# A change to a kernel

A Trainium2 kernel in raw Bass. Each change is traced through the code before it is run; then its result is given, and at the end why.

## The inputs

The reference program's inputs, by name, type and shape:

~~~text
L0_attn_hidden_states: float32 [1, 2048, 1024]
L0_attn_wq: float32 [1024, 1024]
L0_attn_bq: float32 [1024]
L0_attn_wk: float32 [1024, 1024]
L0_attn_bk: float32 [1024]
L0_attn_wv: float32 [1024, 1024]
L0_attn_bv: float32 [1024]
L0_attn_wl: float32 [1024, 1024]
L0_attn_bl: float32 [1024]
L0_ffn_w1: float32 [2752, 1024]
L0_ffn_w2: float32 [2752, 1024]
L0_ffn_w3: float32 [1024, 2752]
~~~

## The kernel

This version passes the check below. Parts that the changes do not touch are left out, as marked.

~~~python
from contextlib import ExitStack
import numpy as np
import concourse.bass as bass
from concourse import mybir
F32 = mybir.dt.float32
F16 = mybir.dt.float16
I32 = mybir.dt.int32
I8 = mybir.dt.int8
ALU = mybir.AluOpType
ACT = mybir.ActivationFunctionType
AX = mybir.AxisListType
P = 128
QUAD = 32
BANK = 512
# ... lines 15 to 18 left out
BLOCK = 64
# ... lines 20 to 26 left out
def strict_compare(bound):
# ... lines 28 to 30 left out
    for k in range(2000):
# ... lines 32 to 34 left out
        if best is None or off < best[0]:
# ... lines 36 to 46 left out
class Count:
    def __init__(self, sem):
        self.sem, self.base, self.off = sem, 0, 0
    def at(self, base):
        self.base, self.off = base, 0
    def mark(self, ins):
        self.off += 1
        return ins.then_inc(self.sem, 1)
    def wait(self, eng):
        eng.wait_ge(self.sem, self.base + self.off)
def layer(nc, x, wq, bq, wk, bk, wv, bv, w1, w2, w3, out):
    TOK, E = x.shape[-2:]
    FF = w1.shape[0]
    HD = QUAD
    HEADS = E // HD
    C = E // P
    T = TOK // P
    SB = TOK // BANK
    ST_BLOCK = BANK // P
    FT = FF // P
    REST = FF - FT * P
    NB = E // BLOCK
    HALVES = E // BANK
    GROUP = 2
# ... lines 71 to 74 left out
    with ExitStack() as whole:
        def sem(name):
            return whole.enter_context(nc.semaphore(name))
        def keep(name, shape, dt=F32):
            return whole.enter_context(nc.sbuf_tensor(name, shape, dt))
        bank = whole.enter_context(nc.psum_tensor("bank", [P, 8, BANK], F32))
# ... lines 81 to 96 left out
        row_max = keep("row_max", [P, QUAD])
        row_sum = keep("row_sum", [P, QUAD])
        inv_sum = keep("inv_sum", [P, QUAD])
# ... lines 100 to 124 left out
def attention(nc, g):
    C, T, E, NB, FT, REST, HEADS, HD, ST_BLOCK = (g[k] for k in "C T E NB FT REST HEADS HD ST_BLOCK".split())
    bank, ident, sem = g["bank"], g["ident"], g["sem"]
# ... lines 128 to 136 left out
    with ExitStack() as mine:
        def sb(name, shape, dt=F32):
            return mine.enter_context(nc.sbuf_tensor(name, shape, dt))
        wT_hi = sb("wT_hi", [P, 3, C, E], F16)
        wT_lo = sb("wT_lo", [P, 3, C, E], F16)
        lo_sum = sb("lo_sum", [P, 2])
        def words(par, m):
            return w12T[:, par, m].rearrange("p i c s -> p (i c s)").bitcast(F32)
        GROUPS = 6
        scales = sb("scales", [P, 2, GROUPS])
# ... lines 147 to 150 left out
        bias = sb("bias", [P, 3, E])
        x_nat = sb("x_nat", [P, 2, E])
        xT_hi = sb("xT_hi", [P, 2, C, P], F16)
        xT_lo = sb("xT_lo", [P, 2, C, P], F16)
        qT = sb("qT", [P, QUAD // 2, HEADS, 2])
# ... lines 156 to 181 left out
        held = sem("held")
# ... lines 183 to 186 left out
        def moments(dve, rows, part, mv, ve, ready, scale=1.0):
            for h in range(2):
                last = nc.vector.bn_stats(part[:, h], rows[:, h * BANK:(h + 1) * BANK])
            seq.mark(last)
            seq.wait(dve)
            dve.sem_inc(held, 1)
            seq.mark(nc.vector.bn_aggr(mv[:], part[:].rearrange("p h s -> p (h s)")))
# ... lines 194 to 205 left out
        def turn(rows, done, to=TURN):
            for h in range(2):
                for c in range(4 * h, 4 * h + 4):
                    last = nc.tensor.transpose(bank[:, to + h, (c % 4) * P:(c % 4 + 1) * P], rows[:, c * P:(c + 1) * P], ident[:])
                last.then_inc(done, 1)
        def split_hi(act, n, hi, turned, hi_done, at=TURN):
            for h in range(2):
                act.wait_ge(turned, 2 * n + h + 1)
                nc.scalar.activation(hi[:, 4 * h:4 * h + 4].rearrange("p c s -> p (c s)"), bank[:, at + h],
                                     ACT.Copy, scale=X_SCALE).then_inc(hi_done, 1)
# ... lines 216 to 221 left out
        SLOTS = 3
        PAIRS = C // 2
# ... lines 224 to 228 left out
        LO_SQUARES = 6
        TOPS = 7
        X_TURN = GROUPS * PAIRS % SLOTS * 2
        def pair_of(n):
            g, i = divmod(n, PAIRS)
            m, half = divmod(g, 2)
            return g, m, (slice(None), m, slice(2 * i, 2 * i + 2), slice(half * BANK, half * BANK + BANK))
        def pair_banks(n):
            return bank[:, n % SLOTS * 2:n % SLOTS * 2 + 2]
        with (nc.sbuf_tensor("w_raw1", [P, C, E], F32) as w_raw1, nc.sbuf_tensor("w_raw2", [P, C - 2, E], F32) as w_raw2,
# ... lines 239 to 249 left out
            def wait_part(eng, g, j):
                eng.wait_ge(w_in[g // 2][g % 2 * GROUP_PARTS + j], 16 if g < 4 else 16 * (P // QUAD))
            @block.sync
            def _(sp):
# ... lines 254 to 257 left out
                by_dim = w_qkv[2].rearrange("(h t a) e -> t a h e", h=HEADS, a=P // QUAD)
                for k in range(LOADS):
                    for a in (0, 2, 1, 3):
                        sp.dma_start(raw_rows(2, k)[a * QUAD:(a + 1) * QUAD], by_dim[k, a]).then_inc(w_in[2][k], 16)
# ... lines 262 to 264 left out
                for m in (2, 0, 1):
                    to = bias[:, m] if m < 2 else qT[:].rearrange("p t h u -> p (t h u)")
                    sp.dma_start(to, b_qkv[m].rearrange("(o n) -> o n", o=1).to_broadcast([P, E])).then_inc(bias_in[m // 2], 16)
            @block.gpsimd
            def _(pool):
# ... lines 270 to 281 left out
                nc.gpsimd.tensor_copy(bias[:, 2].rearrange("p (d h) -> p h d", h=HEADS),
                                      qT[:].rearrange("p t h u -> p (t h u)").rearrange("p (h d) -> p h d", d=HD)).then_inc(bias_turned, 1)
# ... lines 284 to 340 left out
            def _(act):
# ... lines 342 to 348 left out
                for n in range(GROUPS * PAIRS):
# ... lines 350 to 356 left out
                    nc.scalar.activation(wT_hi[dst], pair_banks(n), ACT.Copy, scale=w_scale[:, g:g + 1]).then_inc(w_hi_done, 1)
                split_hi(act, 0, xT_hi[:, 0], x_turned, x_hi_done, X_TURN)
            @block.tensor
            def _(pe):
                def square_lo(n):
                    _, m, (_, _, cs, cols) = pair_of(n)
                    for c in range(cs.start, cs.stop):
                        for at in range(cols.start, cols.stop, P):
                            lo = wT_lo[:, m, c, at:at + P]
                            end = n == GROUPS * PAIRS - 1 and c + 1 == cs.stop and at + P == cols.stop
                            done = nc.tensor.matmul(bank[:, LO_SQUARES, 0:P], lo, lo, start=n == 0 and c == 0 and at == 0, stop=end)
                    if n == GROUPS * PAIRS - 1:
                        done.then_inc(lo_looked, 1)
# ... lines 370 to 377 left out
                for n in range(GROUPS * PAIRS):
# ... lines 379 to 382 left out
                    for c in range(2):
                        for j in range(GROUP_PARTS):
                            if i == 0 and c == 0:
                                wait_part(pe, g, j)
                            last = nc.tensor.transpose(pair_banks(n)[:, c, j * P:(j + 1) * P],
                                                       raw_rows(m, g % 2 * GROUP_PARTS + j)[:, (2 * i + c) * P:(2 * i + c + 1) * P], ident[:])
                    last.then_inc(w_turned, 1)
# ... lines 390 to 393 left out
                    if n == 1:
                        spread_row(0)
                    if i == 3 and g + 1 < GROUPS:
                        turn_top(g + 1)
                    if i == 0 and g > 0:
                        spread_row(g)
                pe.wait_ge(w_lo_done, GROUPS * PAIRS - SLOTS + 1)
                pe.wait_ge(normed, 1)
                turn(x_nat[:, 0], x_turned, X_TURN)
                for n in range(GROUPS * PAIRS - SLOTS, GROUPS * PAIRS):
                    pe.wait_ge(w_lo_done, n + 1)
                    square_lo(n)
                pe.wait_ge(lo_sum_ready, 1)
                nc.tensor.matmul(bank[0:1, TOPS, 0:1], lo_sum[:, 0:1], ones[:, 0:1], start=True, stop=True).then_inc(lo_added, 1)
        qkv = sb("qkv", [P, E])
        codes2 = sb("codes2", [P, E])
        x_res = sb("x_res", [P, E])
        x2_hi = sb("x2_hi", [P, C, P], F16)
        x2_lo = sb("x2_lo", [P, C, P], F16)
        x2_half = sb("x2_half", [P, E], F16)
# ... lines 414 to 438 stand in the diff
        res_done = sem("res_done")
        x1_out = sem("x1_out")
        var2_ready = sem("var2_ready")
        rstd2_ready = sem("rstd2_ready")
        normed2 = sem("normed2")
        x2_turned = sem("x2_turned")
        x2_hi_done = sem("x2_hi_done")
        x2_lo_done = sem("x2_lo_done")
        x2_out = sem("x2_out")
        ff_in = [sem("ff_in0"), sem("ff_in1")]
        absmax_done = sem("absmax_done")
        code_in = [sem(f"code_in{v}") for v in range(EARLY)]
        first_inv = sem("first_inv")
        first_divided = sem("first_divided")
        level_sign = sem("level_sign")
        level_ready = sem("level_ready")
        level_added = sem("level_added")
        codes = [words(0, 0), words(0, 1), codes2[:]]
        ratio, level = words(1, 0), words(1, 1)
        STEP_LEVELS = 3
# ... lines 459 to 463 left out
        scores = mixing.rearrange("p (t h) -> p t h", h=HEADS)
        context = mixing.rearrange("p (t d) -> p t d", d=HD)
        last_mixing = bank[:, 6:8].rearrange("p b n -> p (b n)")
        def scores_of(n):
            return last_mixing.rearrange("p (t h) -> p t h", h=HEADS) if isinstance(n, int) and n == T else scores
        def context_of(n):
            return last_mixing.rearrange("p (t d) -> p t d", d=HD) if isinstance(n, int) and n == T else context
        quadrants = [slice(a * QUAD, (a + 1) * QUAD) for a in range(P // QUAD)]
        HALF = QUAD // 2
        LOOP = (T - 4) // 2
        MARKS = 8
        MIX_FROM = 40
# ... lines 476 to 479 left out
        def first_steps(step):
            step(0, 0, None, attend=False, end=False)
            step(1, 1, None, end=False)
        def middle_steps(eng, step, feed):
            with eng.Fori(0, LOOP) as it:
                for u in range(2):
                    step(it * 2 + 2 + u, u, it)
            last_steps(step, feed)
        def last_steps(step, feed):
            step(T - 2, 0, None, ahead=feed)
# ... lines 490 to 497 left out
        FIRST_LOOKS = 4
        assert 3 * (FT + 1) == 3 * FIRST_LOOKS + 9 * LOOP and REST
        def looks(n, u, it):
            if it is not None:
                places = [u * IN_LOOP[0] + k for k in range(IN_LOOP[u])]
                return [(it * 3 + (2 * FIRST_LOOKS + q) // 3, (2 * FIRST_LOOKS + q) % 3, it * 9 + 2 * FIRST_LOOKS + q, P, q % 2,
                         it * (5, 4)[q % 2] + FIRST_LOOKS + q // 2 + 1, 1 + (q == 0)) for q in places]
            if n < 2:
                return [(j // 3, j % 3, j, P, j % 2, j // 2 + 1, 1) for j in range(FIRST_LOOKS * n, FIRST_LOOKS * (n + 1))]
            first = 2 * FIRST_LOOKS + 9 * LOOP
            return [(j // 3, j % 3, j, P if j < 3 * FT else REST, (j + 1 - first) % 2,
                     (5, 4)[(j + 1 - first) % 2] * LOOP + FIRST_LOOKS + (j - first) // 2 + 1, 1)
                    for j in range(first, first + FIRST_LOOKS)] if n == T - 2 else []
        def turn_high2(eng, n):
            eng.wait_ge(x2_out, 32 * (n + 1))
            eng.wait_ge(x2_hi_done, n + 1)
            eng.sem_inc(held, 1)
            eng.dma_start_transpose(x2_hi[:], x2_half[:]).then_inc(x2_turned, 16)
        def turn_low2(eng, n):
            eng.wait_ge(x2_lo_done, n + 1)
            eng.sem_inc(held, 1)
            eng.dma_start_transpose(x2_lo[:], x2_low).then_inc(x2_turned, 16)
        def store_x2(eng, n):
            eng.wait_ge(x2_turned, 32 * (n + 1))
            eng.sem_inc(held, 1)
            for dram, part in ((x2_hi_dram, x2_hi), (x2_lo_dram, x2_lo)):
                eng.dma_start(dram[bass.ds(n * P, P), :], part[:].rearrange("p c s -> p (c s)")).then_inc(x2_out, 16)
        def sync(sp, feed):
            def load_ff(tile, m, j, rows, slot, times, behind):
                first = tile * P
                sp.wait_ge(absmax_done, j + behind)
                if m == 2:
                    sp.sem_inc(held, 1)
                if m < 2:
                    sp.dma_start(ff_raw[0:rows, slot], (w1, w2)[m][bass.ds(first, rows), :]).then_inc(ff_in[slot], 16)
                else:
                    sp.dma_start(ff_raw[:, slot, 0:C * rows].rearrange("p (t h) -> p t h", t=C),
                                 w3.rearrange("(t p) h -> p t h", p=P)[:, :, bass.ds(first, rows)]).then_inc(ff_in[slot], 16)
            def step(n, u, it, project=True, normalize=True, attend=True, end=True, feed=None, ahead=None):
                todo = looks(n, u, it)
                for look in todo[:2]:
                    load_ff(*look)
                if end:
# ... lines 541 to 543 left out
                if normalize and not (it is None and n + 2 >= T):
                    sp.wait_ge(x_turned, 2 * n + 2)
                    load_x(sp, n + 2, u)
                if feed:
                    sp.wait_ge(projected, 6 * n + 2)
# ... lines 549 to 554 left out
                if end:
                    sp.wait_ge(x2_turned, 32 * (n - 1))
                    sp.sem_inc(held, 1)
                for look in todo[4:]:
                    load_ff(*look)
                if end and attend:
                    load_res(sp, n - 1)
                if feed:
                    store_x2(sp, n - 2)
                    sp.wait_ge(projected, 6 * n + 4)
                    next(feed)
                if it is None and n == 0:
# ... lines 567 to 571 left out
            def tail(feed):
                sp.wait_ge(projected, 6 * T)
# ... lines 574 to 579 left out
                sp.sem_inc(held, 1)
# ... lines 581 to 586 left out
            sp.sem_inc(x2_out, 32)
# ... lines 588 to 590 left out
        def gpsimd(pool, feed):
            def step(n, u, it, project=True, normalize=True, attend=True, end=True, feed=None, ahead=None):
                if feed:
                    next(feed)
                if end:
# ... lines 596 to 598 left out
                if end:
                    inv_std2(n - 2)
                if attend:
# ... lines 602 to 604 left out
                if end:
                    low2(n - 2)
                if attend:
# ... lines 608 to 610 left out
                if attend:
# ... lines 612 to 614 left out
                if ahead:
                    next(ahead)
# ... lines 617 to 629 left out
                        pool.wait_ge(level_added, adds_before(at))
                    nc.gpsimd.tensor_tensor(codes[v], codes[v], level, ALU.add).then_inc(level_added, 1)
            def residual(n):
                pool.wait_ge(ctx_ready, n + 1)
                pool.wait_ge(res_in, 16 * (n + 1))
                rows = x_res[:].rearrange("p (h u d) -> p h u d", u=2, d=HD)
                nc.gpsimd.tensor_tensor(rows, rows, flipped[:].rearrange("p (h d u) -> p h u d", d=HD, u=2), ALU.add).then_inc(res_done, 1)
            def inv_std2(n):
                pool.wait_ge(var2_ready, n + 1)
                nc.gpsimd.tensor_tensor(rstd2[:], var_eps2[:], power[:, 0:1], ALU.pow).then_inc(rstd2_ready, 1)
            def low2(n):
                pool.wait_ge(x2_hi_done, n + 1)
                nc.gpsimd.tensor_tensor(x2_low, x_res[:], x2_half[:], ALU.subtract).then_inc(x2_lo_done, 1)
            def tail(feed):
                residual(T - 2)
                next(feed)
                inv_std2(T - 2)
                next(feed)
                low2(T - 2)
                next(feed)
                residual(T - 1)
# ... lines 651 to 657 stand in the diff
                i = 2 * m + h
                cols = slice(h * BANK, (h + 1) * BANK)
                if m > 0 and h == 0:
                    dve.wait_ge((None, q_ready, k_ready)[m], n + 1)
                if m == 0 and h == 0 and not (it is None and n == 0):
                    dve.wait_ge(v_ready, n)
                dve.wait_ge(projected, 6 * n + i + 1)
                nc.vector.scalar_tensor_tensor(qkv[:, cols], bank[:, (6 * u + i) % PROJ_RING], un_scale[:, i:i + 1],
                                               bias[:, m, cols], ALU.mult, ALU.add).then_inc(evacuated, 1)
            def look_at(tile, m, j, rows, slot, times, behind):
                dve.wait_ge(ff_in[slot], 16 * times)
                if m < 2:
                    part, blocks = slice(0, rows), NB
                else:
                    part, blocks = slice(0, P), C * rows // BLOCK
                if rows == P:
                    to = absmax[:].rearrange("p t m b -> p (t m b)")[:, bass.ds(j * NB, NB)]
                else:
                    to = absmax[part, tile, m, 0:NB] if m < 2 else absmax[:, tile, m, 0::P // rows]
                nc.vector.tensor_reduce(to, ff_raw[part, slot, 0:blocks * BLOCK].rearrange("p (b e) -> p b e", e=BLOCK),
                                        AX.X, ALU.max, apply_absolute_value=True).then_inc(absmax_done, 1)
            def step(n, u, it, project=True, normalize=True, attend=True, end=True, feed=None, ahead=None):
                todo = looks(n, u, it)
# ... lines 681 to 683 left out
                if it is not None:
                    seq.at(before_loop + it * (2 * MARKS) + u * MARKS)
                if attend:
                    evacuate(n - 1, 1 - u, it, 2, 1)
# ... lines 688 to 691 left out
                if normalize:
                    norm_stats(dve, n + 1, 1 - u, (n + 1) // 2 + 1 if it is None else it + 2 + u)
                if end:
                    moments2(n - 2)
                if normalize and not attend:
                    norm_apply(dve, n + 1, 1 - u)
                    look()
                if project:
                    evacuate(n, u, it, 0, 0)
                if attend:
                    center(n, 0)
                if feed:
                    next(feed)
                if normalize and attend:
                    norm_apply(dve, n + 1, 1 - u)
                look()
                if attend:
                    flip_probs(n, 0, end)
                if end:
                    norm2(n - 2)
                if attend:
                    center(n, 1)
                if project:
                    evacuate(n, u, it, 0, 1)
                if feed:
                    next(feed)
                if normalize:
                    split_lo(dve, n + 1, xT_lo[:, 1 - u], xT_hi[:, 1 - u], x_hi_done, x_lo_done)
                if attend:
# ... lines 721 to 728 stand in the diff
                    next(feed)
                if attend:
                    sum_rows()
                look()
                if project:
                    evacuate(n, u, it, 1, 0)
                look()
                if ahead:
                    dve.wait_ge(absmax_done, 3 * FT + 3 + 2)
                    next(ahead)
                if attend:
                    weigh(n - 1, 0)
                if project:
                    evacuate(n, u, it, 1, 1)
                    dve.wait_ge(evacuated, 6 * n + 4)
                    nc.vector.transpose(kT[:].rearrange("p t h u -> p h t u"),
                                        qkv[:].rearrange("p (h d) -> p h d", d=HD)).then_inc(k_ready, 1)
                if project:
                    evacuate(n, u, it, 2, 0)
                if feed:
                    next(feed)
                if attend:
# ... lines 751 to 753 left out
                if it is None and n == 0:
                    invert_first()
                if ahead:
                    next(ahead)
                if it is not None:
# ... lines 759 to 767 left out
            def weigh(n, half):
                part = slice(half * HALF, (half + 1) * HALF)
                dve.wait_ge(context_done, 2 * n + half + 1)
                seq.wait(dve)
                nc.vector.tensor_tensor(probs[:].rearrange("p t h -> p (t h)").rearrange("p (d t u) -> p t d u", t=QUAD, u=2)[:, part],
                                        context_of(n + 1 if isinstance(n, int) else n)[:, part].rearrange("p t (d u) -> p t d u", u=2),
                                        inv_sum[:, part].unsqueeze(2).unsqueeze(3).to_broadcast([P, HALF, HD // 2, 2]),
                                        ALU.mult).then_inc(ctx_read, 1)
            def flip_context(n):
                dve.wait_ge(ctx_read, 2 * n + 2)
                nc.vector.transpose(flipped[:].rearrange("p (h d u) -> p d h u", d=HD, u=2),
                                    probs[:].rearrange("p t h -> p (t h)").rearrange("p (d t u) -> p d u t", t=QUAD, u=2)).then_inc(ctx_ready, 1)
            def turn_v(n):
                dve.wait_ge(evacuated, 6 * n)
                nc.vector.transpose(vT[:].rearrange("p t d u -> p d t u"),
                                    qkv[:].rearrange("p (d h) -> p d h", h=HEADS)).then_inc(v_ready, 1)
# ... lines 784 to 786 left out
            def center(n, half):
                part = slice(half * HALF, (half + 1) * HALF)
                dve.wait_ge(scores_done, 2 * n + half - 1)
                seq.mark(nc.vector.tensor_reduce(row_max[:, part], scores_of(n)[:, part], AX.X, ALU.max))
                seq.wait(dve)
                nc.vector.tensor_tensor(probs[:, part], scores_of(n)[:, part], row_max[:, part].unsqueeze(2).to_broadcast([P, HALF, HEADS]),
                                        ALU.subtract).then_inc(centered, 1)
# ... lines 794 to 798 left out
            def flip_probs(n, half, end):
                part = slice(half * HALF, (half + 1) * HALF)
                dve.wait_ge(exp_done, 2 * n + half - 1)
                if end and half == 0:
                    dve.wait_ge(res_done, n - 1)
                nc.vector.transpose(flipped[:].rearrange("p (t h) -> p t h", h=HEADS)[:, part], probs[:, part]).then_inc(p_ready, 1)
# ... lines 805 to 816 left out
                next(feed)
                center(T, 1)
                next(feed)
                flip_probs(T, 1, True)
                sum_rows()
                next(feed)
                weigh(T - 1, 0)
                next(feed)
                weigh(T - 1, 1)
                flip_context(T - 1)
                next(feed)
                moments2(T - 1)
                next(feed)
                norm2(T - 1)
                next(feed)
            before_loop = GROUPS * 4 + 3 + 2 + 6
            dve.sem_inc(absmax_done, 2)
            dve.wait_ge(consts_set, 6 + LEVELS)
            seq.at(GROUPS * 4 + 3)
            dve.wait_ge(bias_in[0], 32)
# ... lines 837 to 853 stand in the diff
                    split_hi(act, n + 1, xT_hi[:, 1 - u], x_turned, x_hi_done)
                if attend:
                    exponential(n, 1)
                if end:
# ... lines 858 to 877 stand in the diff
                if k == 0:
                    act.wait_ge(first_divided, v + 1)
                if adds_before(at) > 0:
                    act.wait_ge(level_added, adds_before(at))
                nc.scalar.activation(level, ratio, ACT.Sign, scale=COMPARE[k][0], bias=compare_bias[:, k:k + 1]).then_inc(level_sign, 1)
                act.wait_ge(level_sign, at + 1)
                nc.scalar.activation(codes[v] if k == 0 else level, level, ACT.Copy, scale=HALF_STEP[k]).then_inc(level_ready, 1)
            def exponential(n, half):
# ... lines 886 to 903 stand in the diff
                    act.wait_ge(x2_turned, 32 * n)
                nc.scalar.activation(x2_half[:], x_res[:], ACT.Copy).then_inc(x2_hi_done, 1)
            def tail(feed):
# ... lines 907 to 923 stand in the diff
                        next(halfway)
                    to = bank[:, (6 * u + i) % PROJ_RING]
                    cols = slice(h * BANK, (h + 1) * BANK)
                    if not (it is None and n == 0 and i < PROJ_RING):
                        pe.wait_ge(evacuated, 6 * n + i + 1 - PROJ_RING)
                    passes = []
                    for c in range(C):
                        passes.append((xT_hi[:, u, c], wT_hi[:, m, c, cols]))
                        if with_lo:
                            passes.append((xT_hi[:, u, c], wT_lo[:, m, c, cols]))
                        passes.append((xT_lo[:, u, c], wT_hi[:, m, c, cols]))
                    for j, (x, w) in enumerate(passes):
# ... lines 936 to 961 stand in the diff
                for t in range(first, last):
# ... lines 963 to 973 stand in the diff
                for t in range(first, last):
                    half = t // HALF
# ... lines 976 to 991 stand in the diff
                step(n, u, it, with_lo=True, **parts)
            def whole_program(step):
                feed = feed_program(pe)
                first_steps(step)
                middle_steps(pe, step, feed)
                tail(feed)
                for _ in feed:
                    pass
            pe.wait_ge(lo_known, 1)
            has_lo = pe.value_load(lo_sum[0:1, 1:2].bitcast(I32))
            with pe.If(has_lo == 0):
                whole_program(step)
            with pe.Else():
                whole_program(step_with_lo)
        shared = {"ff_raw": ff_raw, "x1_out": x1_out, "x2_out": x2_out, "projected": projected, "evacuated": evacuated, "ctx_read": ctx_read,
                  "x2_turned": x2_turned, "x2_hi_done": x2_hi_done, "x2_lo_done": x2_lo_done, "x2_half": x2_half, "x2_low": x2_low,
                  "x_nat": x_nat, "codes": codes, "level_added": level_added}
        return sync, gpsimd, vector, scalar, tensor, shared
def feed_forward(nc, g):
    C, T, E, NB, FT, REST, SB, HALVES, GROUP, ST_BLOCK = (g[k] for k in "C T E NB FT REST SB HALVES GROUP ST_BLOCK".split())
    bank, ident, sem = g["bank"], g["ident"], g["sem"]
    absmax, compare_bias, power = (g[k] for k in "absmax compare_bias power".split())
    w12T, shared = g["w12T"], g["shared"]
    projected, evacuated, ctx_read, codes, level_added = (shared[k] for k in "projected evacuated ctx_read codes level_added".split())
# ... lines 1016 to 1024 left out
    SLOTS = 3
    ROUNDS = (FT + 1) // GROUP
    UNIT = ((0, 0), (1, 0), (0, 1), (1, 1), (2, 0), (2, 1), (0, 2), (1, 2), (0, 3))
# ... lines 1028 to 1030 left out
    with ExitStack() as mine:
        def sb(name, shape, dt=F32):
            return mine.enter_context(nc.sbuf_tensor(name, shape, dt))
        inv_absmax = sb("inv_absmax", [P, FT + 1, 3, NB])
        w_nat = sb("w_nat", [P, SLOTS, E])
        half = sb("half", [P, 2, E], F16)
        signs = sb("signs", [P, SIGN_RING, E], I8)
        step_part = sb("step_part", [P, E])
        w3T_hi = sb("w3T_hi", [P, 2, E], F16)
        w3T_lo = sb("w3T_lo", [P, 2, E], F16)
        hT_hi = sb("hT_hi", [P, 2, SB * BANK], F16)
        hidden = sb("hidden", [P, 2, BANK])
        hT_lo = sb("hT_lo", [P, 2, SB * BANK], F16)
        x2T = sb("x2T", [P, T, 2, C, P], F16)
        acc = sb("acc", [P, T, E])
        w12T_hi, w12T_lo = w12T[:, :, :, 0], w12T[:, :, :, 1]
        x2T_hi, x2T_lo = x2T[:, :, 0], x2T[:, :, 1]
        def early_half(v, i):
            if v == 2:
                return half[:, i]
# ... lines 1051 to 1069 left out
        held = sem("held3")
        sign_set = sem("sign_set")
        sign_used = sem("sign_used")
# ... lines 1073 to 1097 left out
        def per_block(table, r, v, size):
            m, ahead = UNIT[v]
            rows, cols = rows_of(m, size)
            if size == P:
                part = table[:].rearrange("p t m b -> p (t m b)")[:, bass.ds((r * 2 + ahead) * (3 * NB) + m * NB, NB)]
            else:
                part = table[0:rows, r * 2 + ahead, m, 0:NB] if m < 2 else table[:, r * 2 + ahead, m, 0::P // size]
            return part.unsqueeze(2).to_broadcast([rows, cols // BLOCK, BLOCK])
# ... lines 1106 to 1134 left out
        def sync(sp):
            def load(r, v, size):
                m, ahead = UNIT[v]
                rows, cols = rows_of(m, size)
                unit, slot = r * 6 + v, v % SLOTS
                first = (r * 2 + ahead) * P
                if v >= SLOTS:
                    sp.wait_ge(half_lo_done, unit - SLOTS + 1)
                    sp.sem_inc(held, 1)
                if m < 2:
                    sp.dma_start(w_nat[0:rows, slot], (w1, w2)[m][bass.ds(first, rows), :]).then_inc(w_in[slot], 16)
                else:
                    sp.dma_start(w_nat[:, slot, 0:cols].rearrange("p (t h) -> p t h", t=C),
                                 w3.rearrange("(t p) h -> p t h", p=P)[:, :, bass.ds(first, size)]).then_inc(w_in[slot], 16)
            def turn(r, v, size, halves=(0, 1)):
                m, ahead = UNIT[v]
                rows, par, unit = rows_of(m, size)[0], ahead % 2, r * 6 + v
                if m < 2:
                    if v >= AHEAD:
                        sp.wait_ge(hidden_done[1], (r * 2 + ahead - 2) * 2 + 3)
                        sp.sem_inc(held, 1)
                    first = size if m == 1 and size < P else 0
                    to = [w[:, par, 0 if first else m, :, first:first + size] for w in (w12T_hi, w12T_lo)]
                else:
                    for h in range(HALVES):
                        sp.wait_ge(down_read[h], r * T + 3)
                        sp.sem_inc(held, 1)
                    to = [w[:, par].rearrange("p (c s) -> p c s", s=P) for w in (w3T_hi, w3T_lo)]
                for i in halves:
                    sp.wait_ge((half_hi_done, half_lo_done)[i], unit + 1)
                    sp.sem_inc(held, 1)
                    if m == 2 and size == REST:
                        sp.wait_ge(rest_zero, 1)
                    sp.dma_start_transpose(to[i], half[0:rows, i]).then_inc(w_ready, 16)
            def body(r, sizes, opening=False):
                for w in range(WINDOWS):
# ... lines 1171 to 1176 left out
                    elif w + 1 == WINDOWS and sizes[3]:
# ... lines 1178 to 1184 left out
            def load_acc(first, last):
                sp.wait_ge(x1_out, 16 * T)
                sp.wait_ge(x2_turned, 32 * T)
                for b in range(first, last):
                    tiles = slice(b * ST_BLOCK, (b + 1) * ST_BLOCK)
                    sp.dma_start(acc[:, tiles], x1_dram.rearrange("(t p) e -> p t e", p=P)[:, tiles]).then_inc(acc_in[b], 16)
            def load_tokens(b, count=ST_BLOCK):
                tiles = slice(b * ST_BLOCK, b * ST_BLOCK + count)
                sp.wait_ge(x2_out, 32 * (b * ST_BLOCK + count + 1))
                for part, dram in ((x2T_hi, x2_hi_dram), (x2T_lo, x2_lo_dram)):
                    sp.dma_start(part[:, tiles].rearrange("p t c s -> p t (c s)"),
                                 dram.rearrange("(t p) f -> p t f", p=P)[:, tiles]).then_inc(x2_in[b], 16)
            def turn_early(v):
                m, ahead = UNIT[v]
                for i in range(2):
# ... lines 1200 to 1202 left out
                    sp.dma_start_transpose(w12T[:, ahead, m, i], early_half(v, i)).then_inc(early_ready[v] if v < 2 else w_ready, 16)
# ... lines 1204 to 1208 left out
            sp.sem_inc(w_ready, 64)
            for slot in range(SLOTS):
                sp.sem_inc(w_in[slot], 16)
# ... lines 1212 to 1239 left out
        def gpsimd(pool):
            def divide(r, v, size):
# ... lines 1242 to 1245 left out
                part = w_nat[0:rows, slot, 0:cols].rearrange("p (b e) -> p b e", e=BLOCK)
                nc.gpsimd.tensor_tensor(part, part, per_block(inv_absmax, r, v, size), ALU.mult).then_inc(divided, 1)
            def step_apart(r, v, size):
# ... lines 1249 to 1252 left out
                pool.sem_inc(held, 1)
                nc.gpsimd.tensor_scalar(step_part[0:rows, 0:cols], w_nat[0:rows, slot, 0:cols], float(BOUNDS[APART]),
                                        2 * HALF_STEP[APART], ALU.is_gt, ALU.mult).then_inc(stepped, 1)
            def times_absmax(r, v, size):
# ... lines 1257 to 1263 left out
                part = w_nat[0:rows, v % SLOTS, 0:cols].rearrange("p (b e) -> p b e", e=BLOCK)
                nc.gpsimd.tensor_tensor(part, part, per_block(absmax, r, v, size), ALU.mult).then_inc(rounded, 1)
            def low_half(r, v, size):
                pool.wait_ge(half_hi_done, r * 6 + v + 1)
                if UNIT[v][0] == 2 and size == REST:
                    rest = half[:, 1].rearrange("p (t i h) -> p t i h", t=C, i=2)[:, :, 1]
                    nc.gpsimd.memset(rest, 0.0).then_inc(rest_zero, 1)
                nc.gpsimd.tensor_tensor(part_of(half, v, size, 1), codes_of(v, size), part_of(half, v, size, 0),
                                        ALU.subtract).then_inc(half_lo_done, 1)
            def hidden_lo(r, p, sb_, rows):
                tile, par = r * 2 + p, sb_ % 2
                cols = slice(sb_ * BANK, (sb_ + 1) * BANK)
# ... lines 1276 to 1317 left out
            def early_times(v):
                pool.wait_ge(level_added, (v + 1) * (LEVELS - 1))
                pool.wait_ge(first_set, v + 1)
                part = codes[v].rearrange("p (b e) -> p b e", e=BLOCK)
                nc.gpsimd.tensor_tensor(part, part, first_scaled[:, v].unsqueeze(2).to_broadcast([P, NB, BLOCK]), ALU.mult).then_inc(rounded, 1)
# ... lines 1323 to 1325 left out
            pool.sem_inc(summed, 2)
            pool.sem_inc(rounded, 1)
            pool.sem_inc(divided, EARLY)
            pool.sem_inc(stepped, EARLY)
            pool.sem_inc(step_added, EARLY)
# ... lines 1331 to 1352 left out
        def scalar(act):
# ... lines 1354 to 1363 left out
            def early_high(v):
                act.wait_ge(rounded, v + 2)
                nc.scalar.activation(early_half(v, 0), codes[v], ACT.Copy).then_inc(half_hi_done, 1)
            def high_half(r, v, size):
# ... lines 1368 to 1370 left out
                if UNIT[v][0] == 2 and size == REST:
                    codes = codes_of(v, size).unsqueeze(2).to_broadcast([P, C, 2, REST])
                    nc.scalar.activation(half[:, 0].rearrange("p (t i h) -> p t i h", t=C, i=2), codes, ACT.Copy).then_inc(half_hi_done, 1)
                else:
                    nc.scalar.activation(part_of(half, v, size, 0), codes_of(v, size), ACT.Copy).then_inc(half_hi_done, 1)
# ... lines 1376 to 1383 left out
            def hidden_hi(r, p, sb_, rows):
                tile, par = r * 2 + p, sb_ % 2
                act.wait_ge(hidden_done[par], tile * 2 + sb_ // 2 + 2)
                cols = slice(sb_ * BANK, (sb_ + 1) * BANK)
                nc.scalar.activation(hT_hi[0:rows, p, cols], hidden[0:rows, par], ACT.Copy).then_inc(h_hi_done, 1)
                if rows == REST:
                    nc.scalar.activation(hT_lo[REST:2 * REST, p, cols], hidden[0:rows, par], ACT.Copy).then_inc(h_doubled, 1)
            def drain(r, st, rows):
# ... lines 1392 to 1397 left out
                nc.scalar.activation(hidden[:, st % 2], down_bank(st, 1), ACT.Copy,
# ... lines 1399 to 1422 left out
                        silu(r, w // 2, w % 2 * 2, sizes[w // 2])
                        if turn:
                            high_half(r, v - 1, turn)
                        compare(r, portion(steps, 2, 4), sizes)
                        hidden_hi(r, w // 2, w % 2 * 2, sizes[w // 2])
                        compare(r, portion(steps, 3, 4), sizes)
                        silu(r, w // 2, w % 2 * 2 + 1, sizes[w // 2])
                        continue
                    tiles = T // 2
                    for i in range(tiles):
                        compare(r, portion(steps, i, tiles), sizes)
                        if w == 4 and i == 1:
                            hidden_hi(r, 1, SB - 1, sizes[1])
                        drain(r, (w - 4) * tiles + i, sizes[1])
                        if i == tiles // 2 - 1 and turn:
                            high_half(r, v - 1, turn)
            opening_steps = steps_of(0, FULL)
            early_high(0)
            early_high(1)
            yield
            act.wait_ge(inv_ready, 1)
# ... lines 1444 to 1449 stand in the diff
            yield
            compare(0, opening_steps[4:6], FULL)
            yield
            compare(0, opening_steps[6:7], FULL)
            yield
            silu(0, 0, 0, P)
            silu(0, 0, 1, P)
            compare(0, opening_steps[7:11], FULL)
            hidden_hi(0, 0, 0, P)
            compare(0, opening_steps[11:14], FULL)
            yield
            hidden_hi(0, 0, 1, P)
            compare(0, opening_steps[14:], FULL)
            yield
            rounds(act, body)
        def vector(dve):
            V = nc.vector
            def sum_steps(r, steps, sizes):
                for v, k in steps:
                    rows, cols = rows_of(UNIT[v][0], size_of(v, sizes))
                    unit = r * 6 + v
                    total = bank[0:rows, SUM:SUM + 2].rearrange("p b n -> p (b n)")[:, 0:cols]
                    dve.wait_ge(sign_set, unit * STEPS + k + 1)
                    part = signs[0:rows, ring(v, k), 0:cols]
# ... lines 1474 to 1478 left out
                    if k == 0:
                        V.tensor_scalar(to, part, HALF_STEP[SUMMED[0]], -HALF_STEP[APART], ALU.mult, ALU.add).then_inc(sign_used, 1)
                    else:
                        V.scalar_tensor_tensor(to, part, HALF_STEP[SUMMED[k]], total, ALU.mult, ALU.add).then_inc(sign_used, 1)
# ... lines 1483 to 1490 left out
            def then(ins):
                seq.mark(ins)
# ... lines 1493 to 1500 left out
            def invert(first, last):
                tiles = slice(first, last)
# ... lines 1503 to 1552 left out
            for i in range(2):
                dve.sem_inc(hidden_done[i], 1)
                dve.sem_inc(h_lo_done[i], 1)
                dve.sem_inc(down_read[i], 3)
            dve.sem_inc(sign_used, SIGN_RING + EARLY * STEPS)
            dve.sem_inc(sign_set, EARLY * STEPS)
# ... lines 1559 to 1590 left out
        def tensor(pe):
            def gate_up(r, p, sb_, rows, part=(0, 1), opening=False, slot=None):
                tile, par = r * 2 + p, sb_ % 2
                toks = slice(sb_ * ST_BLOCK, (sb_ + 1) * ST_BLOCK)
# ... lines 1595 to 1603 left out
                else:
                    products = tuple(((0, GATE, gate_done, P), (1, UP, up_done, P))[m] for m in part)
                for m, to, done, outs in products:
# ... lines 1607 to 1617 left out
                    for c in range(C):
                        hi, lo = w12T_hi[:, p, m, c, 0:outs], w12T_lo[:, p, m, c, 0:outs]
                        passes = ((hi, x2T_hi), (hi, x2T_lo), (lo, x2T_hi))
                        for i, (w, x) in enumerate(passes):
                            last = nc.tensor.matmul(dst, w, x[:, toks, c], start=c == 0 and i == 0, stop=c == C - 1 and i == 2)
                            if c == C - 1 and i == 2:
                                last.then_inc(done, 1)
                            if slot is not None:
                                attend_last(slot + 3 * c + i)
            def down(r, st, rows):
                toks = slice(st * P, (st + 1) * P)
# ... lines 1629 to 1635 left out
                for h in range(HALVES):
                    cols = slice(h * BANK, (h + 1) * BANK)
                    if st >= 3:
                        pe.wait_ge(down_read[h], r * T + st + 1)
                    elif st == 0:
                        pe.wait_ge(down_read[h], r * T + 3)
                    for p in range(GROUP):
                        k = slice(0, rows[p])
                        dst = down_bank(st, h)
                        if rows[p] == REST:
                            nc.tensor.matmul(dst, hT_lo[:, p, toks], w3T_hi[:, p, cols], start=p == 0, stop=False)
                            last = nc.tensor.matmul(dst, hT_hi[:, p, toks], w3T_lo[:, p, cols], start=False, stop=p == GROUP - 1)
# ... lines 1648 to 1650 left out
                        last = nc.tensor.matmul(dst, hT_lo[k, p, toks], w3T_hi[k, p, cols], start=False, stop=p == GROUP - 1)
                    last.then_inc(down_done[h], 1)
# ... lines 1653 to 1689 left out
~~~

## The check

Each version is built for the chip and then run in the instruction-level simulator with its race detector on. The run must end, and the outputs must be finite and agree with the reference within bounds. A version can fail by a data race, a semaphore race, a deadlock, NaN or inf, wrong values, a read of memory that it has not written, or a refusal by the build. The simulator fills memory that was never written with NaN and refuses most reads of bytes that still belong to an earlier tile. The race detector takes semaphore waits and drains, with what follows from them, as order. Queue order serves between TensorE's matmuls and transposes, except in the row-tile case below; on another engine it does not order a compute instruction's write after an earlier compute instruction's read, whatever the distance. It also counts as data races, when nothing orders them, two engines on one PSUM bank and 32-partition quadrant, reads included; two matmuls from different row tiles of one tiling mode into one bank and quadrant; and two Pool instructions in which different Q7 cores both read or both write the same 16 partitions, the cores being counted from each operand's start partition. A wait on an engine's compute instruction covers its earlier compute instructions. Most reads of SBUF or PSUM bytes last written under another tensor's name are refused, padding included.

## Change 1, to the kernel above

~~~diff
--- before.py
+++ after.py
@@ -414,25 +414,21 @@
         x2_low = x_res[:].bitcast(F16)[:, 0:E]
         kT = sb("kT", [P, QUAD // 2, HEADS, 2])
         vT = sb("vT", [P, QUAD // 2, HD, 2])
-        diag = sb("diag", [P, QUAD, P])
         probs = sb("probs", [P, QUAD, HEADS])
         flipped = sb("flipped", [P, E])
         ff_raw = sb("ff_raw", [P, 2, E])
         stats2 = sb("stats2", [P, 2, 6])
         norm2_row = sb("norm2_row", [P, 4])
         mean_var2, var_eps2, rstd2 = norm2_row[:, 0:2], norm2_row[:, 2:3], norm2_row[:, 3:4]
-        diag_zero = sem("diag_zero")
         projected = sem("projected")
         evacuated = sem("evacuated")
         q_ready = sem("q_ready")
-        q_placed = sem("q_placed")
         k_ready = sem("k_ready")
         v_ready = sem("v_ready")
         scores_done = sem("scores_done")
         centered = sem("centered")
         exp_done = sem("exp_done")
         p_ready = sem("p_ready")
-        p_placed = sem("p_placed")
         context_done = sem("context_done")
         ctx_read = sem("ctx_read")
         ctx_ready = sem("ctx_ready")
@@ -651,7 +647,6 @@
                 inv_std2(T - 1)
                 low2(T - 1)
             pool.wait_ge(w_turned, GROUPS * PAIRS)
-            pool.memset(diag[:], 0.0).then_inc(diag_zero, 1)
             straight_steps(step, tail, feed)
         def vector(dve, feed):
             def evacuate(n, u, it, m, h):
@@ -721,8 +716,6 @@
                     flip_probs(n, 1, end)
                 if project:
                     dve.wait_ge(evacuated, 6 * n + 2)
-                    if not (it is None and n == 0):
-                        dve.wait_ge(q_placed, 2 * n)
                     nc.vector.transpose(qT[:].rearrange("p t h u -> p h t u"),
                                         qkv[:].rearrange("p (h d) -> p h d", d=HD)).then_inc(q_ready, 1)
                 if feed:
@@ -837,17 +830,10 @@
             dve.wait_ge(bias_turned, 1)
             all_steps(dve, step, tail, feed)
         def scalar(act, feed):
-            def place(half, compact, done):
-                part = slice(half * HALF, (half + 1) * HALF)
-                for rows in quadrants:
-                    last = nc.scalar.activation(diag[rows, part, rows].rearrange("p (t u) h -> p t u h", u=2),
-                                                compact[rows, half * HALF // 2:(half + 1) * HALF // 2], ACT.Copy)
-                last.then_inc(done, 1)
             def step(n, u, it, project=True, normalize=True, attend=True, end=True, feed=None, ahead=None):
                 if attend:
                     make_level(n, 0)
                     exponential(n, 0)
-                    place_probs(n, 0, end)
                 if feed:
                     next(feed)
                 if normalize:
@@ -858,20 +844,14 @@
                     halve2(n - 2)
                 if end and not feed:
                     turn_high2(act, n - 2)
-                if attend:
-                    place_probs(n, 1, end)
                 if end and not feed:
                     turn_low2(act, n - 2)
                 if attend:
                     make_level(n, 1)
-                if project:
-                    place_q(n, 0, attend)
                 if end and not feed:
                     store_x2(act, n - 2)
                 if attend:
                     make_level(n, 2)
-                if project:
-                    place_q(n, 1, attend)
             def make_level(n, i):
                 at = (n - 1) * STEP_LEVELS + i
                 v, k = divmod(at, LEVELS)
@@ -886,18 +866,6 @@
                 act.wait_ge(centered, 2 * n + half - 1)
                 flat = probs[:, half * HALF:(half + 1) * HALF].rearrange("p t h -> p (t h)")
                 nc.scalar.activation(flat, flat, ACT.Exp, scale=float(1 / np.sqrt(np.float32(HD)))).then_inc(exp_done, 1)
-            def place_probs(n, half, end):
-                act.wait_ge(p_ready, 2 * n + half - 1)
-                act.wait_ge(scores_done, 2 * n + half - 1)
-                place(half, flipped[:].rearrange("p (t u h) -> p t u h", u=2, h=HEADS), p_placed)
-            def place_q(n, half, attend):
-                if half == 0:
-                    act.wait_ge(q_ready, n + 1)
-                if attend:
-                    act.wait_ge(context_done, 2 * n + half - 1)
-                else:
-                    act.wait_ge(diag_zero, 1)
-                place(half, qT[:].rearrange("p t h u -> p t u h"), q_placed)
             def halve2(n):
                 act.wait_ge(normed2, n + 1)
                 if not (isinstance(n, int) and n == 0):
@@ -907,17 +875,15 @@
                 next(feed)
                 exponential(T, 0)
                 halve2(T - 2)
-                place_probs(T, 0, True)
                 next(feed)
                 exponential(T, 1)
                 next(feed)
-                place_probs(T, 1, True)
                 next(feed)
                 halve2(T - 1)
                 next(feed)
             straight_steps(step, tail, feed)
         def tensor(pe, feed_program):
-            def project_one(n, u, it, m, with_lo, between=None, share=(0, 2), halfway=None):
+            def project_one(n, u, it, m, with_lo, halfway=None):
                 for h in range(2):
                     i = 2 * m + h
                     if h == 1 and halfway:
@@ -936,26 +902,21 @@
                         ins = nc.tensor.matmul(to, x, w, start=j == 0, stop=j == len(passes) - 1)
                         if j == len(passes) - 1:
                             ins.then_inc(projected, 1)
-                        slot, slots = h * len(passes) + j, 2 * len(passes)
-                        if between and share[0] * slots <= 2 * slot < share[1] * slots:
-                            between((2 * slot - share[0] * slots) * HALF // slots, (2 * slot + 2 - share[0] * slots) * HALF // slots)
             def step(n, u, it, project=True, normalize=True, attend=True, end=True, feed=None, ahead=None,
                          with_lo=False):
-                def score(first, last):
-                    score_part(n, end, first, last)
-                def mix(first, last):
-                    mix_part(n, first, last)
-                def mix_second(first, last):
-                    mix_part(n, HALF + first, HALF + last)
                 if project:
                     pe.wait_ge(x_lo_done, 2 * n + 2)
-                    project_one(n, u, it, 0, with_lo, score if attend else None, (0, 2))
+                    if attend:
+                        score_part(n, end, 0, QUAD)
+                    project_one(n, u, it, 0, with_lo)
                 if normalize:
                     pe.wait_ge(normed, n + 2)
                     turn(x_nat[:, 1 - u], x_turned)
                 if project:
-                    project_one(n, u, it, 1, with_lo, mix if attend else None, (1, 2))
-                    project_one(n, u, it, 2, with_lo, mix_second if attend else None, (0, 1), ahead)
+                    project_one(n, u, it, 1, with_lo)
+                    if attend:
+                        mix_part(n, 0, QUAD)
+                    project_one(n, u, it, 2, with_lo, ahead)
                 if ahead:
                     next(ahead)
             def score_part(n, end, first, last):
@@ -963,11 +924,14 @@
                     half = t // HALF
                     if t == 0:
                         pe.wait_ge(k_ready, n)
-                    if t % HALF == 0:
-                        pe.wait_ge(q_placed, 2 * n + half - 1)
+                    if t == 0:
+                        pe.wait_ge(q_ready, n)
                     if t % HALF == 0 and end and scores_of(n) is scores:
                         pe.wait_ge(ctx_read, 2 * n + half - 3)
-                    ins = nc.tensor.matmul(scores_of(n)[:, t], diag[:, t], kT[:, t // 2, :, t % 2], start=True, stop=True)
+                    if t % HALF == 0:
+                        pe.sem_inc(held, 1)
+                    for rows in quadrants:
+                        ins = nc.tensor.matmul(scores_of(n)[rows, t], qT[rows, t // 2, :, t % 2], kT[rows, t // 2, :, t % 2], start=True, stop=True)
                     if t % HALF == HALF - 1:
                         ins.then_inc(scores_done, 1)
             def mix_part(n, first, last):
@@ -976,16 +940,21 @@
                     if t == 0:
                         pe.wait_ge(v_ready, n)
                     if t % HALF == 0:
-                        pe.wait_ge(p_placed, 2 * n + half - 1)
-                    ins = nc.tensor.matmul(context_of(n)[:, t], diag[:, t], vT[:, t // 2, :, t % 2], start=True, stop=True)
+                        pe.wait_ge(p_ready, 2 * n + half - 1)
+                        pe.wait_ge(centered, 2 * n + half - 1)
+                    if t % HALF == 0:
+                        pe.sem_inc(held, 1)
+                    for rows in quadrants:
+                        ins = nc.tensor.matmul(context_of(n)[rows, t], flipped[rows, t * HEADS:(t + 1) * HEADS], vT[rows, t // 2, :, t % 2],
+                                               start=True, stop=True)
                     if t % HALF == HALF - 1:
                         ins.then_inc(context_done, 1)
             def tail(feed):
                 def attend_last(slot):
-                    if slot < QUAD:
-                        score_part(T, True, slot, slot + 1)
-                    elif MIX_FROM <= slot < MIX_FROM + QUAD:
-                        mix_part(T, slot - MIX_FROM, slot - MIX_FROM + 1)
+                    if slot == 0:
+                        score_part(T, True, 0, QUAD)
+                    elif slot == MIX_FROM:
+                        mix_part(T, 0, QUAD)
                 next(feed)
                 feed.send(attend_last)
             def step_with_lo(n, u, it, **parts):
@@ -1444,6 +1413,7 @@
             for m in range(3):
                 last = nc.scalar.activation(absmax[:, :, m], absmax[:, :, m], ACT.Copy, scale=w_scale[:, m:m + 1])
             last.then_inc(scaled, 1)
+            act.wait_ge(projected, 6 * T)
             compare(0, opening_steps[0:1], FULL)
             early_high(2)
             compare(0, opening_steps[1:4], FULL)
~~~

### Trace

1. Hunks in order.
- 414: drops SBUF `diag` (32·128·4 = 16 KiB per partition) and semaphores `diag_zero`, `q_placed`, `p_placed`.
- 651: drops the Pool memset of `diag`.
- 721: drops the DVE wait on `q_placed` before `qT` is rewritten.
- 837, 858, 886, 907: drop `place`, `place_probs`, `place_q` from ScalarE, with its waits on `p_ready`, `scores_done`, `q_ready`, `context_done`, `diag_zero`.
- 907 to 936: `project_one` loses `between` and `share`; `score_part` and `mix_part` run whole, before m=0 and between m=1 and m=2.
- 963, 976: one 128-row matmul becomes four quadrant matmuls reading `qT` and `flipped`, with `pe.sem_inc(held, 1)`.
- `attend_last`: whole parts at slots 0 and `MIX_FROM`.
- 1444: ScalarE waits `projected` 6·T before the first `compare`.

2. Same mathematics? Old `diag[rows, t, rows]` held `qT[p, t//2, h, t%2]`. The new stationary is `qT[rows, t // 2, :, t % 2]`, [32, 32] with step 2, against the same `kT`. For the mix, the old block held `flipped[p, t*32+h]`, which is the new slice. The off-diagonal blocks were zero, so the sums agree. All operands are fp32.

3. Are the operands legal? Each lhsT and rhs starts at partition 0, 32, 64 or 96, and the output starts at the same partition, giving tile (32a, 32a). The Trainium skill's TensorE page allows those starts. The output is 32 columns in one bank: t 0..15 fills 512 floats, t 16..31 the next bank.

4. Do different row tiles meet in one bank and quadrant? Row tile a writes quadrant a only, for scores and for context, so four concurrent tiles share a bank but never a quadrant. `start=True` clears bits only in that bank and quadrant (PSUM page of the Trainium skill), and no open group lives there. Against 128-row matmuls in the same banks the tiling mode differs, so queue order serves on TensorE; against the other engines that read these banks, order comes here from semaphores. For step T in banks 6:8, the earlier users include the `turn` transposes; `pe.wait_ge(x_lo_done, 2 * n + 2)` at n = T-1 comes after both readers of the last turn. For other steps, context is evacuated before `ctx_read`.

5. Can DVE overwrite `qT` while PE reads it? In step n the order is `center(n, 0)`, `center(n, 1)`, then the `qT` transpose. `center(n, 1)` waits `scores_done` 2n: n=1 gives 2, n=2 gives 4, n=15 gives 30. PE raises it twice per step on the last quadrant of t=15 and t=31. One increment on the last matmul covers the earlier row tiles, since matmuls complete in program order by the TensorE page. The same wait covers `kT`. Before the first read, `q_ready` ≥ n holds n increments after step n-1, and `k_ready` the same.

6. Can `flipped` change under the mix? Writers are `flip_probs` and `flip_context`. PE waits `p_ready` 2n-1 and 2n per half. `flip_context(n-1)` waits `ctx_read` 2n, and `weigh(n - 1, 1)` waited `context_done` 2n, thus after every mix read. The next `flip_probs` follows on the same queue behind that wait, and half 0 waits `res_done` for the Pool reader.

7. Mixing banks: context goes over the scores in the same half. PE waits `centered` 2n+half-1, raised after both DVE reads of the half. Next scores wait `ctx_read` 2n+half-3, which is `weigh(n-2, half)`: n=2 gives 1 and 2. Half 0 and half 1 are different banks, so DVE may read one while PE writes the other.

8. `weigh(n-1, 0)` writes across all of `probs` while only `context_done` 2n-1 is known. Does `flip_probs(n, 1)` still read? `weigh` also does `seq.wait(dve)`, and `sum_rows` stands after `flip_probs(n, 1)`; its lines are left out, but if it marks as the other helpers do, that wait covers the earlier transpose. No removed line took part in that order.

9. Deadlock in the steady step? PE step n starts `score_part` needing `q_ready` n, `k_ready` n, `ctx_read` 2n-2, all from DVE step n-1. Project m=0 and the turn need nothing later than `norm_apply`. The m=1 projections finish before the mix. The mix needs `p_ready` 2n; on DVE that precedes `evacuate(n, u, it, 1, 0)` and needs, of PE's work in this step, only scores, projections of m=0 and the turn. The m=2 half needs evacuations from m=0 at most if the ring holds four; the constant is left out, and a ring of three would ask for `evacuated` 6n+3, which DVE also reaches before or after `weigh`, itself fed by the finished mix.

10. Tail: slot 40 now waits `p_ready` 2T, where half 1 used to wait at slot 56. Does DVE reach `flip_probs(T, 1)` without PE work past 40? It needs `exponential(T, 1)`; ScalarE runs its first, second and third feed portions before it. `silu`, the visible gate consumer, is in the fifth. DVE feed lines are left out, but they could not use silu results before `flip_probs(T, 1)` even in the old order, since ScalarE waited `p_ready` there first. No cycle appears.

11. The new `act.wait_ge(projected, 6 * T)` precedes `exponential(T, 0)`. Does PE need that exponential to reach 6T? Projections of step T-1 precede the tail, and step T-1's exponentials precede the second feed portion. No cycle.

12. What order vanished with `place_*`? Feed-forward buffers are allocated after attention's and may reuse its addresses; `signs` and `half` could lie over `wT_hi`. ScalarE formerly learned of PE progress through `context_done`; the new wait gives it the end of all projections before `compare` and `early_high(2)`. `early_high(0)` and `(1)` go before it; their targets are left out. `split_hi` writes `xT_hi` behind `x_turned`, which covers older PE reads.

13. Addresses behind `diag` move down 16 KiB, so `probs`, `flipped` and `ff_raw` may meet another part of `acc`. `load_acc` waits `x1_out` 16·T and `x2_turned` 32·T, after the last residual and its `flipped` reads. Any later use of `ff_raw` in the second half is unseen. SBUF use of attention only shrinks.

14. `held` has only increments in view and no waits. `project_one(..., with_lo, ahead)` fits the new signature. `between` has no printed caller left.

15. Weighing: no printed line leads to a failure. The riskiest new access is PE reading `flipped` directly, closed by `weigh`'s `context_done` wait before `flip_context`. Residual doubt rests on address reuse in the left-out lines. The forecast is a pass.

Verdict before the run: it passes the check (chance of passing: 75 in 100).

### Result

The version passed the check. It also gave the right result on a Trainium2 chip.

## Why change 1 passed

A near version failed with a data race:

~~~text
RaceCondition: Single-core race (core 0)
WRITE(signs) without proper synchronization with prior op READ(wT_hi) which is PE instruction #5717, but this WRITE is only synchronized with PE instructions through #5711.
Prior Instruction I-8560 :  PE Matmult out=[dt.float32@bank_set:[[4096, 128], [1, 512]]] in=[dt.float16@wT_hi_set+10240:[[24576, 128], [1, 512]], dt.float16@xT_lo_set+1280:[[2048, 128], [1, 128]]] start_tensor_calc=False stop_tensor_calc=False tile_size=(128, 128) tile_position=(0, 0) 
[cut]
~~~

From that version to this one:

~~~diff
--- before.py
+++ after.py
@@ -1414,4 +1414,5 @@
                 last = nc.scalar.activation(absmax[:, :, m], absmax[:, :, m], ACT.Copy, scale=w_scale[:, m:m + 1])
             last.then_inc(scaled, 1)
+            act.wait_ge(projected, 6 * T)
             compare(0, opening_steps[0:1], FULL)
             early_high(2)
~~~

The place most easily broken was ScalarE's order against the last projections. `act.wait_ge(projected, 6 * T)` keeps it right: each step raises `projected` six times, on each group's last matmul, so 6·T covers every `wT_hi` read.

The near version differs only by that line. Its message says a write to `signs`, likely a sign pass of `compare`, was ordered only through PE #5711, while #5717 read `wT_hi`. So the two share addresses. Offsets taken in elements: `xT_lo` 1280 = 1024 + 256 is u=1, c=2; `wT_hi` 10240 = 8192 + 2048 is m=1, c=2, h=0. With two passes per c, that is the group's sixth matmul, so #5711 is likely the last before m=1.

In the passing kernel `place_q` at step T-1 waited `context_done` up to 2T-2, raised inside m=2's first half and hence after all m=1 matmuls. The change deleted that wait.

The rule comes from the check: only semaphore waits, drains and what follows from them order two engines. The TensorE page adds that matmuls complete in program order, which makes one count suffice.

The trace in hindsight. The forecast was right. Step 12 decided it: it named the lost `context_done` order, `signs` over `wT_hi`, and the new wait; the near message confirms that overlap. 

Recounted: slot 56 = 40 + 16; `ctx_read` 1 and 2 at n=2; `scores_done` 2n before the `qT` rewrite. Steps 8, 9, 10, 11 and 13 rested on left-out lines: `sum_rows`, `PROJ_RING`, the feed portions and later reuse. The pass settles those for the checker, and the chip run gave the right result. Step 15 ranked direct reads of `flipped` as riskiest; the near version shows the projection wait guarded the sharper hazard.

To carry over. When a change deletes an engine's instructions together with their semaphore waits, check whether that engine's later writes to buffers that may reuse another engine's operands relied on those waits, and which count replaces them.
